# Rotary causal attention block with slot-based mixture of experts

A Trainium2 kernel in raw Bass, and a series of changes to it. Each change is traced through the code, then its result is given.

The kernel takes 8 batch elements through causal attention with a rotary latent key, a residual normalisation and slot routing, then through 16 experts in pairs, then through a combine pass. For a batch element every engine walks the same list from `batch_schedule` and does its own part of each step. Tensor writes into three PSUM ring pairs, `misc` and `ybank`; for a batch element, `filled` and `drained` counts from `fill_count` order the ring fills against their readers, and `misc_filled` and `misc_drained` counts from `misc_count` do so for `misc`. For the rotary part Vector writes the cosine product into `rope` in `latent`, and Pool adds the sine product `rot` in `wqk`, raising `roped` and later `k_low`. Dependent Vector instructions in a norm and in a few other steps are linked by `dve_chain`: each link increments it on completion and waits for the new total.

## The inputs

The reference program's inputs, by name, type and shape:

~~~text
L0_attn_x: float32 [8, 512, 256]
L0_attn_c_attn_w: float32 [768, 256]
L0_attn_c_attn_b: float32 [768]
L0_attn_q2l_w: float32 [32, 16]
L0_attn_q2l_b: float32 [32]
L0_attn_kv2l_w: float32 [32, 16]
L0_attn_kv2l_b: float32 [32]
L0_attn_l2o_w: float32 [16, 32]
L0_attn_l2o_b: float32 [16]
L0_attn_wqk_w: float32 [32, 32]
L0_attn_wqk_b: float32 [32]
L0_attn_cproj_w: float32 [256, 256]
L0_attn_cproj_b: float32 [256]
L0_ffn_norm_g: float32 [256]
L0_ffn_norm_b: float32 [256]
L0_ffn_slot_g: float32 [256]
L0_ffn_slot_b: float32 [256]
L0_ffn_scale: float32 [1]
L0_ffn_slot_embeds: float32 [16, 64, 256]
L0_ffn_Wg: float32 [16, 256, 512]
L0_ffn_bg: float32 [16, 512]
L0_ffn_Wu: float32 [16, 256, 512]
L0_ffn_bu: float32 [16, 512]
L0_ffn_Wd: float32 [16, 512, 256]
L0_ffn_bd: float32 [16, 256]
~~~

## The kernel

This version passes the check below. Parts that the changes do not touch are left out, as marked.

~~~python
import concourse.bass as bass
from concourse import mybir
B, T, C = 8, 512, 256
H, HD, L = 16, 16, 32
E, S, F, DO = 16, 64, 512, 256
P = 128
GH = P // L
G = H // GH
NT = T // P
NC = C // P
NS = E * S // P
NF = F // P
NP = E // 2
TERMS = 3
KS_ROWS = TERMS * L
EPS = 1e-5
SCALE = float(L) ** -0.5
MASKED = -1e30
RSQRT_MAGIC = 1597463007.0
NEWTON = 3
RING = 3
ST_LAG = 13
def batch_schedule():
    steps = [("xT",), ("qk", 0), ("qk", 1), ("v",), ("latent", 0), ("latent", 1), ("wqk", 0), ("wqk", 1)]
    units = 2 * NT * G
    for u in range(units + ST_LAG + 6):
        if u in (2, 10):
            steps.append(("latent", u // 8 + 2))
        if u in (7, 15):
            steps.append(("wqk", u // 8 + 2))
        if u < units:
            steps.append(("max", u // 8, u % 8 // 2, u % 2))
        if u >= 9 and (u - 9) % 8 == 0 and (u - 9) // 8 < G:
            steps.append(("negmax", (u - 9) // 8))
        v = u - ST_LAG
        if 0 <= v < units:
            steps.append(("exp", v // 8, v % 8 // 2, v % 2))
        w = v - 2
        if w >= 0 and w % 2 == 1 and w < units:
            steps.append(("pv", w // 8, w % 8 // 2))
            if w % 8 == 7:
                steps.append(("y", w // 8))
        if v - 5 >= 0 and (v - 5) % 8 == 7 and (v - 5) // 8 < G:
            steps.append(("ynorm", (v - 5) // 8))
    steps += [("ynorm", G - 1)] if ("ynorm", G - 1) not in steps else []
    steps += [("cproj",), ("zT",), ("s1", 0), ("s1", 1), ("c1norm", 0), ("s1", 2), ("c1norm", 1), ("s1", 3),
              ("c1norm", 2), ("s2", 0), ("c1norm", 3), ("s2", 1), ("e2norm", 0), ("c2", 0), ("d", 0),
              ("e2norm", 1), ("s2", 2), ("d", 1), ("c2", 1), ("slots", 0), ("e2norm", 2), ("s2", 3), ("d", 2),
              ("e2norm", 3), ("c2", 2), ("d", 3), ("c2", 3), ("slots", 1)]
    return steps
PAIR_STEPS = ("xT", "qk", "v", "latent", "max", "exp", "cproj", "zT", "s1", "s2", "d", "c2", "slots")
MISC_STEPS = ("wqk", "negmax", "ynorm")
def block_kernel(nc, a, out):
    f32, f32r, bf16, i32 = mybir.dt.float32, mybir.dt.float32r, mybir.dt.bfloat16, mybir.dt.int32
    ALU, ACT, AX = mybir.AluOpType, mybir.ActivationFunctionType, mybir.AxisListType
# ... lines 56 to 58 left out
    PAIRS = len(pair_no)
    FILLS = [len(range(r, PAIRS, RING)) for r in range(RING)]
    x1_dram = nc.dram_tensor("x1_dram", (B, P, NT * C), f32).ap()
    c2_dram = nc.dram_tensor("c2_dram", (B, P, NS * T), f32).ap()
    sl_dram = nc.dram_tensor("sl_dram", (E, P, NC, B, S), f32).ap()
    KB = 1024
    at = [(nc.sbuf_base + 63) // 64 * 64]
    def place(name, shape, dt, offset=None):
        size = 2 if dt == bf16 else 4
        for n in shape[1:]:
            size *= n
        size = (size + 31) // 32 * 32
        base = at[0] if offset is None else offset
        if offset is None:
            at[0] += size
        assert base + size <= nc.sbuf_usable_end, (name, base + size)
        return nc.alloc_sbuf_tensor_at(name, shape, dt, offset=base)
# ... lines 76 to 185 left out
    ring = [nc.alloc_psum_tensor(f"ring{r}", [P, 2, 512], f32) for r in range(RING)]
    misc = nc.alloc_psum_tensor("misc", [P, 512], f32)
    ybank = nc.alloc_psum_tensor("ybank", [P, 512], f32)
# ... lines 189 to 225 left out
    out_ready, out_stored = sem("out_ready"), sem("out_stored")
    def slot(step):
        return pair_no[step] % RING
    def fill_count(b, step, done=1):
        return b * FILLS[slot(step)] + pair_no[step] // RING + done
    def misc_count(b, step, done=1):
        return b * len(misc_no) + misc_no[step] + done
    def bcast(ap, shape):
        return ap.to_broadcast(shape)
    GBD_DVE, BIAS_DVE, SE_NORM_DVE, SE_DVE, SETUP_DVE = 1, 3, 26, 29, 32
    SETUP_ACT, SETUP_PE = NC, 5
    SETUP_LOADS = 16 * (13 + 3 * (P // HD) + 3 * GH)
    SETUP_LOADS2 = 16 * (2 * (P // HD) + GH + H + 1)
    BATCH_CHAIN, COMBINE_CHAIN = 42, 26
    HIGHS = 1 + 2 * NC + 2 * (NS // 2)
# ... lines 241 to 243 left out
    EXPERT_FILLS = len(expert_steps) // RING
    expert_no = {s: n for n, s in enumerate(expert_steps)}
    def eslot(step):
        return expert_no[step] % RING
    def ecount(p, step, done=1):
        return B * FILLS[eslot(step)] + p * EXPERT_FILLS + expert_no[step] // RING + done
    def ccount(q, i, done=1):
        return B * FILLS[i] + NP * EXPERT_FILLS + q + done
    def mm3(dst, lh, ll, rh, rl, first, last):
        nc.tensor.matmul(dst, lh, rh, start=first, stop=False)
        nc.tensor.matmul(dst, ll, rh, start=False, stop=False)
        return nc.tensor.matmul(dst, lh, rl, start=False, stop=last)
    def fp(ap):
        return ap.bitcast(f32)
    def apart(engine):
        engine.sem_inc(waited, 1)
    def repeat(engine, round_, n):
        round_(0)
        with engine.Fori(1, n) as i:
            round_(i)
    with nc.Block() as block:
        @block.sync
        def _(sp):
# ... lines 267 to 301 left out
            def batch(b):
                sp.wait_ge(drained[slot(("slots", 1))], b * FILLS[slot(("slots", 1))])
                apart(sp)
                for i in range(2):
# ... lines 306 to 311 left out
                for st in steps:
                    if st[0] == "wqk":
                        g, src = st[1], stg[st[1] % 2]
                        sp.wait_ge(misc_drained, misc_count(b, st))
                        apart(sp)
                        sp.wait_ge(k_low, b * G + g + 1)
                        apart(sp)
                        for h in range(GH):
# ... lines 320 to 324 left out
                            )):
                                dst, part = qks[n * L:(n + 1) * L, g, h, :, :], src[rows, w, :]
                                sp.dma_start(fp(dst), fp(part)).then_inc(stacked[g], 16)
                    elif st[0] == "negmax":
                        g = st[1]
                        sp.wait_ge(misc_drained, misc_count(b, st))
                        apart(sp)
                        for h in range(GH):
                            sp.dma_start(fp(qks[KS_ROWS:KS_ROWS + 2, g, h, 0, :]),
                                         fp(mts[g % 2][2 * h:2 * h + 2, :])).then_inc(max_placed[g], 16)
                    elif st[0] == "cproj":
                        sp.wait_ge(x1_ready, b + 1)
                        apart(sp)
                        sp.dma_start(x1_dram[b, :, :], x1[:, :, :]).then_inc(x1_stored, 16)
                    elif st[0] == "c2":
                        n = st[1]
                        sp.wait_ge(drained[slot(st)], fill_count(b, st))
                        apart(sp)
                        sp.dma_start(c2_dram[b, :, 2 * n * T:2 * (n + 1) * T], c2s[n % 2][:, :, :]).then_inc(c2_stored[n % 2], 16)
                    elif st[0] == "slots":
                        n = st[1]
                        sp.wait_ge(drained[slot(st)], fill_count(b, st))
                        apart(sp)
                        for d in range(NC):
# ... lines 349 to 371 left out
            def pair(p):
                for i in range(2):
                    sp.wait_ge(w_high, (2 * p + i + 1) * 4)
                    apart(sp)
                    sp.wait_ge(w_low, (2 * p + i + 1) * 3)
                    apart(sp)
                    sp.wait_ge(w_low_pool, 2 * p + i + 1)
                    apart(sp)
                    sp.wait_ge(drained[eslot(("down", i))], ecount(p, ("down", i)))
                    apart(sp)
                    load_expert(p + 1, i)
            repeat(sp, pair, NP - 1)
            def load_batch(b, i):
                sp.dma_start(x1b[i][:, :, :], x1_dram[b, :, :]).then_inc(x1_loaded, 16)
                sp.dma_start(c2[:, :, :], c2_dram[b, :, :]).then_inc(c2_loaded, 16)
# ... lines 387 to 405 left out
            def combine_two(q):
                for i in range(2):
                    combine(q, i, True)
# ... lines 409 to 413 left out
        def _(pool):
            nc.gpsimd.memset(wl[:, :, :], 0.0).then_inc(pool_ready, 1)
            nc.gpsimd.memset(wq[:, :], 0.0).then_inc(pool_ready, 1)
            nc.gpsimd.memset(cw[:, :, :], 0.0).then_inc(pool_ready, 1)
            nc.gpsimd.memset(ident[:, :], 0.0).then_inc(pool_ready, 1)
            nc.gpsimd.memset(identb[:, :], 0.0).then_inc(pool_ready, 1)
            nc.gpsimd.memset(maskb[:, :], 0.0).then_inc(pool_ready, 1)
            nc.gpsimd.memset(pick[:, :], 0.0).then_inc(pool_ready, 1)
            nc.gpsimd.memset(ones[:, :], 1.0).then_inc(pool_ready, 1)
            nc.gpsimd.memset(va[:, :, :, :], 1.0).then_inc(pool_ready, 1)
            nc.gpsimd.memset(ones2[:, :], 1.0).then_inc(pool_ready, 1)
            pool.wait_ge(pool_ready, 10)
            for m in (ident, identb):
                nc.gpsimd.affine_select(out=m[:, :], in_=m[:, :], compare_op=ALU.not_equal, fill=1.0, base=0,
                                        pattern=[[-1, P]], channel_multiplier=1).then_inc(pool_ready, 1)
            nc.gpsimd.affine_select(out=maskb[:, :], in_=maskb[:, :], compare_op=ALU.is_ge, fill=MASKED, base=0,
                                    pattern=[[-1, P]], channel_multiplier=1).then_inc(pool_ready, 1)
            nc.gpsimd.affine_select(out=pick[:, :], in_=pick[:, :], compare_op=ALU.not_equal, fill=1.0, base=-HD,
                                    pattern=[[-L, GH], [0, L]], channel_multiplier=1).then_inc(pool_ready, 1)
            pool.wait_ge(setup_dve, GBD_DVE)
            g3 = gbd[:, :].rearrange("p (h o) -> p h o", o=HD)
            nc.gpsimd.affine_select(out=g3, in_=g3, compare_op=ALU.is_ge, fill=0.0, base=0,
                                    pattern=[[-HD, P // HD], [0, HD]], channel_multiplier=1).then_inc(pool_ready, 1)
            pool.wait_ge(pool_ready, 15)
            nc.gpsimd.affine_select(out=g3, in_=g3, compare_op=ALU.is_ge, fill=0.0, base=HD - 1,
                                    pattern=[[HD, P // HD], [0, HD]], channel_multiplier=-1).then_inc(pool_ready, 1)
            def batch(b):
                last_use = fill_count(b, ("cproj",)) - FILLS[slot(("cproj",))]
                pool.wait_ge(drained[slot(("cproj",))], max(last_use, 0) if isinstance(b, int) else last_use)
                pool.dma_start(x[:, :, :], a["x"][b, :, :].rearrange("(n p) c -> p n c", p=P)).then_inc(x_loaded, 16)
                for st in steps:
                    if st[0] == "wqk":
                        g = st[1]
                        pool.wait_ge(shuffled, b * G + g + 1)
                        nc.gpsimd.tensor_tensor(out=rot[:, :, :], in0=rot[:, :, :], in1=sin2, op=ALU.mult).then_inc(sined, 1)
                        pool.wait_ge(sined, b * G + g + 1)
                        pool.wait_ge(drained[slot(("latent", g))], fill_count(b, ("latent", g)))
                        nc.gpsimd.tensor_tensor(out=rope[:, :, :], in0=rope[:, :, :], in1=rot[:, :, :], op=ALU.add).then_inc(roped, 1)
                        pool.wait_ge(k_high, b * G + g + 1)
                        nc.gpsimd.tensor_tensor(out=stg[g % 2][:, 3, :], in0=rope[:, 1, :], in1=fp(stg[g % 2][:, 2, :]),
                                                op=ALU.subtract).then_inc(k_low, 1)
                    elif st[0] == "exp" and st[3] == 1:
                        g, j = st[1:3]
                        pool.wait_ge(drained[slot(("exp", g, j, 0))], fill_count(b, ("exp", g, j, 0)))
                        pool.wait_ge(drained[slot(st)], fill_count(b, st))
                        apart(pool)
                        m = pt[j % 2][:, :, 0:P]
                        nc.gpsimd.affine_select(out=m, in_=m, compare_op=ALU.is_ge, fill=0.0, base=0,
                                                pattern=[[0, GH], [1, P]], channel_multiplier=-1).then_inc(masked, 1)
                    elif st[0] == "zT":
                        pool.wait_ge(z_high, b + 1)
                        nc.gpsimd.tensor_tensor(out=zl[:, :, :], in0=z[:, :, :], in1=fp(zh[:, :, :]), op=ALU.subtract).then_inc(z_low, 1)
                    elif st[0] == "c1norm":
                        n = st[1]
                        pool.wait_ge(cs_recip, b * NT + n + 1)
                        apart(pool)
                        nc.gpsimd.tensor_scalar(out=c1[:, n, :], in0=c1[:, n, :], scalar1=RCS[:, n:n + 1], scalar2=None,
                                                op0=ALU.mult).then_inc(c1_ready, 1)
            repeat(pool, batch, B)
            def split_low(p, i):
                n = 2 * p + i
                pool.wait_ge(w_high, n * 4 + 3)
                pool.wait_ge(w_loaded[i], (p + 1) * 80)
                nc.gpsimd.tensor_tensor(out=wul[i][:, :, :], in0=wu[i][:, :, :], in1=fp(wuh[i][:, :, :]), op=ALU.subtract).then_inc(w_low_pool, 1)
            def expert(p, i, more):
                if more:
                    split_low(p + i, 1 - i)
                for f in range(NF):
                    n = (2 * p + i) * NF + f
                    pool.wait_ge(hid_high, n + 1)
                    nc.gpsimd.tensor_tensor(out=hl[:, f, :], in0=hid[f % 2][:, :], in1=fp(hh[:, f, :]), op=ALU.subtract).then_inc(hid_low, 1)
            split_low(0, 0)
            def pair(p):
                for i in range(2):
                    expert(p, i, True)
# ... lines 489 to 491 left out
            def combine_two(q):
                for i in range(2):
                    b = 2 * q + i
                    pool.wait_ge(eo_high, b + 1)
                    nc.gpsimd.tensor_tensor(out=eol[i][:, :, :], in0=eo[:, :, b, :], in1=fp(eoh[i][:, :, :]), op=ALU.subtract).then_inc(eo_low, 1)
            repeat(pool, combine_two, B // 2)
        @block.scalar
        def _(act):
# ... lines 500 to 502 left out
            def batch(b):
                for st in steps:
# ... lines 505 to 507 left out
                    if st[0] == "xT":
                        act.wait_ge(full, fill_count(b, st))
                        nc.scalar.activation(xth[:, :, :], tile[:, :, :], ACT.Copy).then_inc(high, 1)
                    elif st[0] == "qk":
                        act.wait_ge(full, fill_count(b, st))
                        for m in range(NC):
                            n = NC * st[1] + m
                            nc.scalar.activation(qth[:, n, :], tile[:, m, :], ACT.Identity, bias=bqk[:, n:n + 1]).then_inc(high, 1)
                    elif st[0] == "latent":
                        g = st[1]
                        act.wait_ge(full, fill_count(b, st))
                        act.wait_ge(shuffled, b * G + g)
                        if g == 0:
# ... lines 521 to 523 left out
                    elif st[0] == "wqk":
                        g = st[1]
                        s = stg[g % 2]
                        act.wait_ge(stacked[(g + 2) % G], (b + (g >= 2)) * 3 * GH * 16)
                        act.wait_ge(roped, b * G + g + 1)
                        nc.scalar.activation(s[:, 2, :], rope[:, 1, :], ACT.Copy).then_inc(k_high, 1)
                        act.wait_ge(misc_filled, misc_count(b, st))
                        nc.scalar.activation(s[:, 1, :], misc[:, :], ACT.Identity, bias=bwq[:, 0:1]).then_inc(q_high, 1)
# ... lines 532 to 536 left out
                    elif st[0] == "exp":
                        g, j, hp = st[1:]
                        n = T - j * P
                        act.wait_ge(full, fill_count(b, st))
                        nc.scalar.activation(pt[j % 2][:, 2 * hp:2 * hp + 2, 0:n], tile[:, :, 0:n], ACT.Exp, scale=SCALE).then_inc(empty, 1)
                    elif st[0] == "y":
# ... lines 543 to 546 left out
                    elif st[0] == "zT":
                        act.wait_ge(z_ready, b + 1)
                        nc.scalar.activation(zh[:, :, :], z[:, :, :], ACT.Copy).then_inc(z_high, 1)
                        act.wait_ge(empty, fill_count(b, st))
                        nc.scalar.activation(xnh[:, :, :], xn[:, :, :], ACT.Copy).then_inc(xn_high, 1)
                    elif st[0] == "s1":
# ... lines 553 to 564 left out
                    elif st[0] == "d":
                        n = st[1]
                        act.wait_ge(full, fill_count(b, st))
                        dst = dh[:, :, n % 2 * 256:n % 2 * 256 + 256].rearrange("p n (k s) -> p k n s", k=2)
                        for k in range(2):
                            nc.scalar.activation(dst[:, k], tile[:, k, :].rearrange("p (n s) -> p n s", n=NT), ACT.Copy).then_inc(high, 1)
                    elif st[0] == "c2":
                        n = st[1]
                        act.wait_ge(full, fill_count(b, st))
                        act.wait_ge(c2_stored[n % 2], (b * 2 + n // 2) * 16)
                        nc.scalar.activation(c2s[n % 2][:, :, :], tile[:, :, :], ACT.Copy).then_inc(empty, 1)
                    elif st[0] == "slots":
                        n = st[1]
                        act.wait_ge(full, fill_count(b, st))
                        act.wait_ge(sl_stored, (b * 2 + n) * NC * 16)
                        for d in range(NC):
# ... lines 581 to 585 left out
            def split_high(p, i, k):
                act.wait_ge(w_loaded[i], (p + 1) * 80)
                if k == 0:
                    act.wait_ge(filled[eslot(("down", i))], ecount(p, ("down", i)) - EXPERT_FILLS)
                nc.scalar.activation(highs[i][k][:, :, :], raw[i][k][:, :, :], ACT.Copy).then_inc(w_high, 1)
            def hid_split(p, i, f):
                if f == 0:
                    before = ecount(p, ("down", 0)) if i else ecount(p, ("down", 1)) - EXPERT_FILLS
                    act.wait_ge(filled[eslot(("down", 1 - i))], before)
                act.wait_ge(drained[eslot(("gu", i, f))], ecount(p, ("gu", i, f)))
                nc.scalar.activation(hh[:, f, :], hid[f % 2][:, :], ACT.Copy).then_inc(hid_high, 1)
            def down_bias(p, i):
                st = ("down", i)
                act.wait_ge(filled[eslot(st)], ecount(p, st))
                if i == 0:
                    act.wait_ge(filled[eslot(("eo", 1))], ecount(p, ("eo", 1)) - EXPERT_FILLS)
                for o in range(NC):
                    done = nc.scalar.activation(dt_[:, o, :, i, :], ring[eslot(st)][:, o, :].rearrange("p (b s) -> p b s", b=B),
                                                ACT.Identity, bias=bias_e[i][:, 2 * NF + o:2 * NF + o + 1])
                done.then_inc(drained[eslot(st)], 1)
# ... lines 606 to 621 left out
            def pair(p):
                for i in range(2):
                    expert(p, i, True)
# ... lines 625 to 627 left out
            def combine_two(q):
                for i in range(2):
                    b = 2 * q + i
                    act.wait_ge(filled[i], ccount(q, i, 0))
                    if i == 0:
                        act.wait_ge(drained[eslot(("eo", 1))], ecount(NP - 1, ("eo", 1)))
                        act.wait_ge(drained[eslot(("eo", 0))], ecount(NP - 1, ("eo", 0)))
                    nc.scalar.activation(eoh[i][:, :, :], eo[:, :, b, :], ACT.Copy).then_inc(eo_high, 1)
                    act.wait_ge(c2_loaded, (b + 1) * 16)
                    for k in range(NS // 2):
                        nc.scalar.activation(c2h[i][:, 2 * k:2 * k + 2, :], c2[:, 2 * k:2 * k + 2, :], ACT.Copy).then_inc(c2_high, 1)
            repeat(act, combine_two, B // 2)
        @block.vector
        def _(dve):
            count = [0]
            def link(ins):
                count[0] += 1
                ins.then_inc(setup_dve, 1)
                dve.wait_ge(setup_dve, count[0])
            def rsqrt(link, var, v, y, t):
                link(nc.vector.tensor_scalar(out=v, in0=var, scalar1=EPS, scalar2=None, op0=ALU.add))
                link(nc.vector.tensor_scalar(out=y.bitcast(i32), in0=v.bitcast(i32), scalar1=-0.5, scalar2=RSQRT_MAGIC, op0=ALU.mult, op1=ALU.add))
                for _ in range(NEWTON):
                    link(nc.vector.scalar_tensor_tensor(out=t, in0=y, scalar=-0.5, in1=y, op0=ALU.mult, op1=ALU.mult))
                    link(nc.vector.tensor_tensor(out=t, in0=t, in1=v, op=ALU.mult))
                    link(nc.vector.scalar_tensor_tensor(out=y, in0=t, scalar=1.5, in1=y, op0=ALU.add, op1=ALU.mult))
# ... lines 654 to 680 left out
                                               op0=ALU.subtract, op1=ALU.mult)
            link(last)
            assert count[0] == SE_NORM_DVE
            link(nc.vector.tensor_scalar(out=sg[:, :], in0=sg[:, :], scalar1=ss[:, 0:1], scalar2=None, op0=ALU.mult))
            link(nc.vector.tensor_scalar(out=sb_[:, :], in0=sb_[:, :], scalar1=ss[:, 0:1], scalar2=None, op0=ALU.mult))
            for c in range(NC):
                dve.wait_ge(setup_pe, 4 + c)
                src = (ring[2], ring[0])[c]
                link(nc.vector.tensor_scalar(out=seT[:, c, :].rearrange("p (k s) -> p k s", k=2), in0=src[:, :, :],
                                             scalar1=sg[:, c:c + 1], scalar2=sb_[:, c:c + 1], op0=ALU.mult, op1=ALU.add))
                assert count[0] == SE_DVE + c
            for c in range(NC):
                dve.wait_ge(setup_act, c + 1)
                link(nc.vector.tensor_tensor(out=sel_[:, c, :], in0=seT[:, c, :], in1=fp(seh[:, c, :]), op=ALU.subtract))
            assert count[0] == SETUP_DVE, count[0]
            def batch(b):
                chain = [0]
                def blink(ins):
                    chain[0] += 1
                    ins.then_inc(dve_chain, 1)
                    dve.wait_ge(dve_chain, b * BATCH_CHAIN + chain[0])
                    apart(dve)
                def norm(src, dst, nmean, n):
                    for k in range(n):
                        last = nc.vector.bn_stats(stats[:, k, :], src[:, k, :])
                    blink(last)
                    for k in range(n):
                        last = nc.vector.bn_aggr(meanvar[:, k, :], stats[:, k, :])
                    blink(last)
                    rsqrt(blink, meanvar[:, 0:n, 1], nv[:, 0:n], ny[:, 0:n], nt_[:, 0:n])
                    for k in range(n):
                        last = nc.vector.tensor_scalar(out=dst[:, k, :], in0=src[:, k, :], scalar1=meanvar[:, k, 0:1],
                                                       scalar2=ny[:, k:k + 1], op0=ALU.subtract, op1=ALU.mult)
                    return last
                for st in steps:
                    if st[0] in PAIR_STEPS:
                        tile = ring[slot(st)]
                        full, empty = filled[slot(st)], drained[slot(st)]
                    if st[0] == "xT":
                        dve.wait_ge(high, b * HIGHS + 1)
                        nc.vector.tensor_tensor(out=xtl[:, :, :], in0=tile[:, :, :], in1=fp(xth[:, :, :]), op=ALU.subtract).then_inc(empty, 1)
                    elif st[0] == "qk":
                        dve.wait_ge(high, b * HIGHS + 1 + NC * (st[1] + 1))
                        for m in range(NC):
                            n = NC * st[1] + m
                            last = nc.vector.scalar_tensor_tensor(out=qtl[:, n, :], in0=tile[:, m, :], scalar=bqk[:, n:n + 1],
                                                                  in1=fp(qth[:, n, :]), op0=ALU.add, op1=ALU.subtract)
                        last.then_inc(empty, 1)
                    elif st[0] == "v":
                        dve.wait_ge(full, fill_count(b, st))
                        for k in range(2):
                            last = nc.vector.tensor_tensor(
                                out=va[:, 2 * k:2 * k + 2, :, 0:HD],
                                in0=tile[:, k, :].rearrange("p (t h o) -> p t h o", t=2, o=HD),
                                in1=bcast(bv[:, :].rearrange("p (h o) -> p h o", o=HD).unsqueeze(1), [P, 2, H, HD]), op=ALU.add)
                        last.then_inc(empty, 1)
                    elif st[0] == "latent":
                        g = st[1]
                        dve.wait_ge(lat_biased, (b * G + g + 1) * 2)
                        dve.wait_ge(roped, b * G + g)
                        apart(dve)
                        nc.vector.stream_shuffle(rot[:, :, :], lat[:, :, :], [i ^ 1 for i in range(L)]).then_inc(shuffled, 1)
                        dve.wait_ge(k_low, b * G + g)
                        if g:
                            dve.wait_ge(misc_filled, misc_count(b, ("wqk", g - 1)))
                        for w in range(2):
                            last = nc.vector.scalar_tensor_tensor(out=rope[:, w, :], in0=tile[:, w, :], scalar=blat[:, w:w + 1],
                                                                  in1=cos[:, :], op0=ALU.add, op1=ALU.mult)
                        last.then_inc(empty, 1)
                    elif st[0] == "wqk":
                        g = st[1]
                        dve.wait_ge(q_high, b * G + g + 1)
                        nc.vector.scalar_tensor_tensor(out=stg[g % 2][:, 0, :], in0=misc[:, :], scalar=bwq[:, 0:1],
                                                       in1=fp(stg[g % 2][:, 1, :]), op0=ALU.add, op1=ALU.subtract).then_inc(misc_drained, 1)
                    elif st[0] == "max":
                        g, i, hp = st[1:]
                        dve.wait_ge(full, fill_count(b, st))
                        nc.vector.tensor_reduce(out=mx[:, g, i, 2 * hp:2 * hp + 2], in_=tile[:, :, 0:(i + 1) * P], axis=AX.X,
                                                op=ALU.max).then_inc(empty, 1)
                    elif st[0] == "negmax":
                        g = st[1]
                        dve.wait_ge(drained[slot(("max", g, NT - 1, 1))], fill_count(b, ("max", g, NT - 1, 1)))
                        dve.wait_ge(drained[slot(("max", g, NT - 1, 0))], fill_count(b, ("max", g, NT - 1, 0)))
                        dve.wait_ge(drained[slot(("max", g, NT - 2, 1))], fill_count(b, ("max", g, NT - 2, 1)))
                        blink(nc.vector.tensor_scalar(out=negmax[:, g, :, :, 0].bitcast(f32r), in0=mx[:, g, :, :], scalar1=-1.0,
                                                      scalar2=None, op0=ALU.mult))
                        nc.vector.scalar_tensor_tensor(out=negmax[:, g, :, :, 1].bitcast(f32r), in0=mx[:, g, :, :], scalar=-1.0,
                                                       in1=negmax[:, g, :, :, 0], op0=ALU.mult, op1=ALU.subtract).then_inc(neg_ready, 1)
                    elif st[0] == "ynorm":
                        g = st[1]
                        dve.wait_ge(misc_filled, misc_count(b, st))
                        nc.vector.reciprocal(rc[:, :], misc[:, :]).then_inc(misc_drained, 1)
                        dve.wait_ge(misc_drained, misc_count(b, st))
                        nc.vector.tensor_tensor(out=yn[:, g, :], in0=ys[:, :], in1=rc[:, :], op=ALU.mult).then_inc(y_normed, 1)
                    elif st[0] == "cproj":
                        dve.wait_ge(full, fill_count(b, st))
                        nc.vector.tensor_tensor(out=x1[:, :, :].rearrange("p (k t) c -> p k (t c)", k=2), in0=tile[:, :, :],
                                                in1=x[:, :, :].rearrange("p (k t) c -> p k (t c)", k=2), op=ALU.add).then_inc(empty, 1)
                        dve.wait_ge(empty, fill_count(b, st))
                        norm(x1, x1, 0, NT).then_inc(x1_ready, 1)
                        dve.wait_ge(x1_ready, b + 1)
                        norm(x1, z, 0, NT).then_inc(z_ready, 1)
                    elif st[0] == "zT":
                        dve.wait_ge(full, fill_count(b, st))
                        for c in range(NC):
                            last = nc.vector.tensor_scalar(out=xn[:, c, :], in0=tile[:, c, :], scalar1=ng[:, c:c + 1], scalar2=nb_[:, c:c + 1],
                                                           op0=ALU.mult, op1=ALU.add)
                        last.then_inc(empty, 1)
                        dve.wait_ge(xn_high, b + 1)
                        nc.vector.tensor_tensor(out=xnl[:, :, :], in0=xn[:, :, :], in1=fp(xnh[:, :, :]), op=ALU.subtract).then_inc(xn_low, 1)
                    elif st[0] == "s1":
                        n = st[1]
                        dve.wait_ge(full, fill_count(b, st))
                        blink(nc.vector.tensor_reduce(out=M1[:, n:n + 1], in_=tile[:, :, :], axis=AX.XY, op=ALU.max))
                        nc.vector.tensor_scalar(out=M1[:, n:n + 1], in0=M1[:, n:n + 1], scalar1=-1.0, scalar2=None, op0=ALU.mult).then_inc(s1_max, 1)
                    elif st[0] == "c1norm":
                        n = st[1]
                        src = ("s1", n)
                        dve.wait_ge(drained[slot(src)], fill_count(b, src))
                        nc.vector.reciprocal(RCS[:, n:n + 1], CS[:, n:n + 1]).then_inc(cs_recip, 1)
                    elif st[0] == "s2":
                        n = st[1]
                        dve.wait_ge(full, fill_count(b, st))
                        m = M2[:, 2 * n:2 * n + 2]
                        blink(nc.vector.tensor_reduce(out=m, in_=tile[:, :, :], axis=AX.X, op=ALU.max))
                        nc.vector.tensor_scalar(out=m, in0=m, scalar1=-1.0, scalar2=None, op0=ALU.mult).then_inc(s2_max, 1)
                    elif st[0] == "e2norm":
                        n = st[1]
                        src = ("s2", n)
                        dve.wait_ge(drained[slot(src)], fill_count(b, src))
                        blink(nc.vector.reciprocal(RES[:, 2 * n:2 * n + 2], ES[:, 2 * n:2 * n + 2]))
                        for k in range(2):
# ... lines 813 to 829 left out
            def split_low(p, i, k):
                dve.wait_ge(w_high, (2 * p + i) * 4 + k + 1)
                nc.vector.tensor_tensor(out=lows[i][k][:, :, :], in0=raw[i][k][:, :, :], in1=fp(highs[i][k][:, :, :]),
                                        op=ALU.subtract).then_inc(w_low, 1)
            def expert(p, i, more):
                for f in range(NF):
# ... lines 836 to 839 left out
                    nc.vector.scalar_tensor_tensor(out=hid[f % 2][:, :], in0=ring[eslot(st)][:, 1, :], scalar=bias_e[i][:, NF + f:NF + f + 1],
                                                   in1=gate[f % 2][:, :], op0=ALU.add, op1=ALU.mult).then_inc(drained[eslot(st)], 1)
                    if more and f != 2:
                        split_low(p + i, 1 - i, f)
                if i == 1:
                    for k in range(2):
                        st = ("eo", k)
                        dve.wait_ge(filled[eslot(st)], ecount(p, st))
                        nc.vector.tensor_copy(eo[:, p, 4 * k:4 * k + 4, :].rearrange("p (k b) o -> p k (b o)", k=2),
                                              ring[eslot(st)][:, :, :]).then_inc(drained[eslot(st)], 1)
            for k in (0, 1, 3):
                split_low(0, 0, k)
            def pair(p):
                for i in range(2):
                    expert(p, i, True)
            repeat(dve, pair, NP - 1)
            expert(NP - 1, 0, True)
            expert(NP - 1, 1, False)
            def combine_two(q):
                chain = [0]
                def clink(ins):
                    chain[0] += 1
                    ins.then_inc(dve_chain, 1)
                    dve.wait_ge(dve_chain, B * BATCH_CHAIN + q * COMBINE_CHAIN + chain[0])
                    apart(dve)
                for i in range(2):
                    b = 2 * q + i
                    for k in range(NS // 2):
                        dve.wait_ge(c2_high, b * (NS // 2) + k + 1)
                        nc.vector.tensor_tensor(out=c2l[i][:, 2 * k:2 * k + 2, :], in0=c2[:, 2 * k:2 * k + 2, :],
                                                in1=fp(c2h[i][:, 2 * k:2 * k + 2, :]), op=ALU.subtract).then_inc(c2_low, 1)
                    dve.wait_ge(filled[i], ccount(q, i))
                    dve.wait_ge(x1_loaded, (b + 1) * 16)
                    dve.wait_ge(out_stored, 2 * q * 16)
                    y = y3[i]
                    nc.vector.tensor_tensor(out=y[:, :, :].rearrange("p (k t) c -> p k (t c)", k=2), in0=ring[i][:, :, :],
                                            in1=x1b[i][:, :, :].rearrange("p (k t) c -> p k (t c)", k=2), op=ALU.add).then_inc(drained[i], 1)
                    dve.wait_ge(drained[i], ccount(q, i))
                    for k in range(NT):
                        last = nc.vector.bn_stats(st3[:, k, :], y[:, k, :])
                    clink(last)
                    for k in range(NT):
                        last = nc.vector.bn_aggr(mv3[:, k, :], st3[:, k, :])
                    clink(last)
                    rsqrt(clink, mv3[:, :, 1], v3[:, :], r3_[:, :], t3[:, :])
                    for k in range(NT):
                        last = nc.vector.tensor_scalar(out=y[:, k, :], in0=y[:, k, :], scalar1=mv3[:, k, 0:1], scalar2=r3_[:, k:k + 1],
                                                       op0=ALU.subtract, op1=ALU.mult)
                    last.then_inc(out_ready, 1)
                assert chain[0] == COMBINE_CHAIN, chain[0]
            repeat(dve, combine_two, B // 2)
        @block.tensor
        def _(pe):
            pe.wait_ge(loaded, SETUP_LOADS)
            nc.tensor.matmul(misc[:, 0:P], kvr[:, :], l2r[:, :], start=True, stop=True).then_inc(setup_pe, 1)
            pe.wait_ge(pool_ready, 16)
            for c in range(NC):
                for m in range(NC):
                    last = nc.tensor.matmul(ring[0][:, c, m * P:(m + 1) * P], wv[:, m, c * P:(c + 1) * P], gbd[:, :], start=True, stop=True)
            last.then_inc(setup_pe, 1)
            pe.wait_ge(setup_dve, BIAS_DVE)
            for m in range(NC):
                dst = ring[1][:, 0, m * P:(m + 1) * P]
# ... lines 903 to 913 left out
            def batch(b):
                for st in steps:
                    if st[0] in PAIR_STEPS:
                        tile = ring[slot(st)]
                        full, empty = filled[slot(st)], drained[slot(st)]
                        pe.wait_ge(empty, fill_count(b, st, 0))
                    elif st[0] in MISC_STEPS:
                        pe.wait_ge(misc_drained, misc_count(b, st, 0))
                    def ready(src):
                        pe.wait_ge(drained[slot(src)], fill_count(b, src))
                    if st[0] == "xT":
                        pe.wait_ge(x_loaded, (b + 1) * 16)
# ... lines 926 to 954 left out
                    elif st[0] == "wqk":
                        pe.wait_ge(roped, b * G + st[1] + 1)
                        nc.tensor.matmul(misc[:, :], wq[:, :], rope[:, 0, :], start=True, stop=True).then_inc(misc_filled, 1)
                    elif st[0] == "max":
                        g, i, hp = st[1:]
# ... lines 960 to 1085 left out
            def pair(p):
                for st in expert_steps:
                    expert_step(p, st)
            repeat(pe, pair, NP)
            def combine_two(q):
                for i in range(2):
                    b = 2 * q + i
                    pe.wait_ge(drained[i], ccount(q, i, 0))
                    pe.wait_ge(c2_low, (b + 1) * (NS // 2))
                    pe.wait_ge(eo_low, b + 1)
                    for t in range(NT):
                        rows = slice(t * P, (t + 1) * P)
                        for n in range(NS):
                            last = mm3(ring[i][:, t // 2, t % 2 * DO:(t % 2 + 1) * DO], c2h[i][:, n, rows], c2l[i][:, n, rows],
                                       eoh[i][:, n, :], eol[i][:, n, :], n == 0, n == NS - 1)
                    last.then_inc(filled[i], 1)
            repeat(pe, combine_two, B // 2)
def kernel(**inputs):
# ... lines 1104 to 1106 left out
    def blocks(v):
        return np.ascontiguousarray(v.reshape(-1, P).T)
# ... lines 1109 to 1112 left out
    arrays = {
        "x": n["x"], "c_attn_w": n["c_attn_w"], "w_attn_t": n["c_attn_w"].T,
        "b_qk": blocks(n["c_attn_b"][0:2 * C]), "b_v": blocks(n["c_attn_b"][2 * C:3 * C]),
        "cos_t": np.tile(np.cos(angle), (GH, 1)), "sin_t": np.tile(np.sin(angle) * sign, (GH, 1)),
# ... lines 1117 to 1125 left out
    aps = {k: nc.dram_tensor(f"in_{k}", v.shape, mybir.dt.from_np(v.dtype), kind="ExternalInput").ap() for k, v in arrays.items()}
    out = nc.dram_tensor("out", (B, T, C), mybir.dt.float32, kind="ExternalOutput").ap()
# ... lines 1128 to 1131 left out
~~~

## The check

Each version is built for the chip and then run in the instruction-level simulator with its race detector on. The run must end, and the outputs must be finite and agree with the reference within bounds. A version can fail by a data race (a PSUM bank conflict among them), a semaphore race, a deadlock, NaN or inf, wrong values, a read of memory that it has not written, or a refusal by the build. The simulator fills memory that was never written with NaN and refuses most reads of bytes that still belong to an earlier tile.

## Change 1, to the kernel above

~~~diff
--- before.py
+++ after.py
@@ -19,9 +19,9 @@
 RSQRT_MAGIC = 1597463007.0
 NEWTON = 3
 RING = 3
-ST_LAG = 13
+ST_LAG = 17
 def batch_schedule():
-    steps = [("xT",), ("qk", 0), ("qk", 1), ("v",), ("latent", 0), ("latent", 1), ("wqk", 0), ("wqk", 1)]
+    steps = [("xT",), ("qk", 0), ("qk", 1), ("v",), ("latent", 0), ("wqk", 0), ("latent", 1), ("wqk", 1)]
     units = 2 * NT * G
     for u in range(units + ST_LAG + 6):
         if u in (2, 10):
@@ -446,12 +446,6 @@
                         g = st[1]
                         pool.wait_ge(shuffled, b * G + g + 1)
                         nc.gpsimd.tensor_tensor(out=rot[:, :, :], in0=rot[:, :, :], in1=sin2, op=ALU.mult).then_inc(sined, 1)
-                        pool.wait_ge(sined, b * G + g + 1)
-                        pool.wait_ge(drained[slot(("latent", g))], fill_count(b, ("latent", g)))
-                        nc.gpsimd.tensor_tensor(out=rope[:, :, :], in0=rope[:, :, :], in1=rot[:, :, :], op=ALU.add).then_inc(roped, 1)
-                        pool.wait_ge(k_high, b * G + g + 1)
-                        nc.gpsimd.tensor_tensor(out=stg[g % 2][:, 3, :], in0=rope[:, 1, :], in1=fp(stg[g % 2][:, 2, :]),
-                                                op=ALU.subtract).then_inc(k_low, 1)
                     elif st[0] == "exp" and st[3] == 1:
                         g, j = st[1:3]
                         pool.wait_ge(drained[slot(("exp", g, j, 0))], fill_count(b, ("exp", g, j, 0)))
@@ -699,11 +693,11 @@
                     chain[0] += 1
                     ins.then_inc(dve_chain, 1)
                     dve.wait_ge(dve_chain, b * BATCH_CHAIN + chain[0])
-                    apart(dve)
                 def norm(src, dst, nmean, n):
                     for k in range(n):
                         last = nc.vector.bn_stats(stats[:, k, :], src[:, k, :])
                     blink(last)
+                    apart(dve)
                     for k in range(n):
                         last = nc.vector.bn_aggr(meanvar[:, k, :], stats[:, k, :])
                     blink(last)
@@ -749,6 +743,12 @@
                         last.then_inc(empty, 1)
                     elif st[0] == "wqk":
                         g = st[1]
+                        dve.wait_ge(sined, b * G + g + 1)
+                        dve.wait_ge(drained[slot(("latent", g))], fill_count(b, ("latent", g)))
+                        nc.vector.tensor_tensor(out=rope[:, :, :], in0=rope[:, :, :], in1=rot[:, :, :], op=ALU.add).then_inc(roped, 1)
+                        dve.wait_ge(k_high, b * G + g + 1)
+                        nc.vector.tensor_tensor(out=stg[g % 2][:, 3, :], in0=rope[:, 1, :], in1=fp(stg[g % 2][:, 2, :]),
+                                                op=ALU.subtract).then_inc(k_low, 1)
                         dve.wait_ge(q_high, b * G + g + 1)
                         nc.vector.scalar_tensor_tensor(out=stg[g % 2][:, 0, :], in0=misc[:, :], scalar=bwq[:, 0:1],
                                                        in1=fp(stg[g % 2][:, 1, :]), op0=ALU.add, op1=ALU.subtract).then_inc(misc_drained, 1)
@@ -861,7 +861,6 @@
                     chain[0] += 1
                     ins.then_inc(dve_chain, 1)
                     dve.wait_ge(dve_chain, B * BATCH_CHAIN + q * COMBINE_CHAIN + chain[0])
-                    apart(dve)
                 for i in range(2):
                     b = 2 * q + i
                     for k in range(NS // 2):
@@ -878,6 +877,7 @@
                     for k in range(NT):
                         last = nc.vector.bn_stats(st3[:, k, :], y[:, k, :])
                     clink(last)
+                    apart(dve)
                     for k in range(NT):
                         last = nc.vector.bn_aggr(mv3[:, k, :], st3[:, k, :])
                     clink(last)
~~~

The change raises `ST_LAG` to 17, puts `("wqk", 0)` before `("latent", 1)`, moves the `rope` add and `k_low` subtraction from gpsimd to vector, and replaces the `apart(dve)` in `blink` and `clink` by one before each `bn_aggr` loop. Two things are to be checked: whether every vector wait on `roped` follows the vector step that supplies its count, and whether the chained vector instructions stay ordered by `dve_chain` waits alone.

The list now reads `("latent", 0)`, `("wqk", 0)`, `("latent", 1)`, `("wqk", 1)`, with latent 2 at u = 2, wqk 2 at u = 7, latent 3 at u = 10 and wqk 3 at u = 15. Vector's latent g waits `dve.wait_ge(roped, b * G + g)`, and each Vector `wqk` adds one, so b*4 + g increments stand ahead of that wait. Inside `wqk` the add needs Pool's `sined` and Vector's own latent drain. Scalar's `k_high` then needs that `roped` and `stacked[(g + 2) % G]`, filled two groups earlier. Each wait follows its supplier.

`blink` and `clink` still attach `then_inc(dve_chain, 1)` and wait for the new total. The Trainium skill, "VectorE: DVE Perf Modes", says a semaphore makes a same-engine read-after-write safe; `apart` only raised `waited`. A norm holds 2 + 11 = 13 links; two norms and four each from `negmax`, `s1`, `s2` and `e2norm` give 42, and `combine_two` gives 26, matching both constants. The larger lag leaves `negmax` at u = 9 + 8g ahead of the first `exp` at 17 + 8g. Its three `drained` waits, on max units 8g + 5 to 8g + 7, still name three different slots, since those pair steps are neighbours or two apart.

Verdict: it passes the check.

Result: the version passed the check.

## Change 2, on top of change 1

~~~diff
--- before.py
+++ after.py
@@ -19,9 +19,9 @@
 RSQRT_MAGIC = 1597463007.0
 NEWTON = 3
 RING = 3
-ST_LAG = 17
+ST_LAG = 11
 def batch_schedule():
-    steps = [("xT",), ("qk", 0), ("qk", 1), ("v",), ("latent", 0), ("wqk", 0), ("latent", 1), ("wqk", 1)]
+    steps = [("xT",), ("qk", 0), ("qk", 1), ("v",), ("latent", 0), ("latent", 1), ("wqk", 0), ("wqk", 1)]
     units = 2 * NT * G
     for u in range(units + ST_LAG + 6):
         if u in (2, 10):
~~~

The change lowers `ST_LAG` from 17 to 11 and places `("latent", 1)` ahead of `("wqk", 0)` in the opening steps. Two things are to be checked: whether `roped` can reach `b * G + 1` before the vector engine must pass its wait in `("latent", 1)`, and whether each group's `negmax` rows are placed in `qks` before its first `exp` step needs them.

In batch 0 Vector completes latent 0, which raises `shuffled` to 1, and goes on to `("latent", 1)`. There it must pass `dve.wait_ge(roped, b * G + g)`, which asks for 1. In the version it starts from, the line that raises `roped` is the `rope` add in Vector's own `wqk` step, and `("wqk", 0)` now stands behind `("latent", 1)` in Vector's stream. `roped` is 0, so Vector waits for an add it can only issue after this wait.

The other engines close in behind it. Scalar passes latent 1, since `shuffled` is 1, and stops in wqk 0 at `act.wait_ge(roped, b * G + g + 1)`. Tensor stops at the same count before the `misc` matmul. Pool has raised `sined` for group 0 and stops in wqk 1, where `shuffled` must be 2; that shuffle sits behind Vector's wait. Sync needs `misc_drained` from wqk 0.

The second place is in order: `negmax` stands at u = 9 + 8g and the first `exp` at 11 + 8g. Neither is reached; every engine is parked.

Verdict: it deadlocks.

Result: the version deadlocked.

~~~text
DeadlockException: Deadlock detected!
simulate(): machine quiescent with 13 timeline(s) still parked — deadlock:
  Core 0: DVE waits for an instruction of its own.
  The program has branches, so an instruction said to be still to come may never run.
  Core 0: DVE is stuck at I-2210 (EventSemaphore, just before kernel.py:736): roped (Sem121) is 0 and must be >= 1. DVE I-2218 (TensorTensor, kernel.py:748) would add 1, but comes 6 instructions after this wait, on the same engine; 7 more instructions would add to it.
  Core 0: PE is stuck at I-3664 (Matmult, kernel.py:957): roped (Sem121) is 0 and must be >= 1. DVE I-2218 (TensorTensor, kernel.py:748) would add 1, but comes 6 instructions after I-2210, where DVE is stuck; 7 more instructions would add to it.
[cut]
~~~

## Change 3, to the kernel above

~~~diff
--- before.py
+++ after.py
@@ -19,9 +19,9 @@
 RSQRT_MAGIC = 1597463007.0
 NEWTON = 3
 RING = 3
-ST_LAG = 13
+ST_LAG = 17
 def batch_schedule():
-    steps = [("xT",), ("qk", 0), ("qk", 1), ("v",), ("latent", 0), ("latent", 1), ("wqk", 0), ("wqk", 1)]
+    steps = [("xT",), ("qk", 0), ("qk", 1), ("v",), ("latent", 0), ("wqk", 0), ("latent", 1), ("wqk", 1)]
     units = 2 * NT * G
     for u in range(units + ST_LAG + 6):
         if u in (2, 10):
~~~

The change raises `ST_LAG` from 13 to 17 and places `("wqk", 0)` before `("latent", 1)` in the opening steps. Two things are to be checked: whether the new order of `latent` and `wqk` lets the waits on `roped`, `k_low` and `misc_filled` be met on every engine, and whether the three `drained` waits in `negmax` cover all writes of `mx` for the group.

Pool's wqk 0 needs `shuffled` at b*4 + 1 and the drain of latent 0, both made by Vector's latent 0. Pool's add raises `roped` to b*4 + 1. On that count Scalar raises `k_high`, Pool `k_low`, Tensor `misc_filled` through its `misc` matmul, then Scalar `q_high`, on which Vector's wqk 0 finishes. None of this uses latent 1, which now comes next and asks for `roped` and `k_low` at b*4 + 1 and for that `misc_filled`. Latent 2 at u = 2 follows wqk 1, and latent 3 at u = 10 follows wqk 2 at u = 7, so each count has its supplier earlier on every engine.

`negmax` of group g waits on the drains of max units 8g + 5, 8g + 6 and 8g + 7. `exp` starts at u = 17, so in groups 0 and 1 these are three neighbouring pair steps and take three slots. In groups 2 and 3 an `exp` stands between them: n, n + 2 and n + 4 modulo 3 again differ. Each increment sits on the `tensor_reduce` writing `mx`, and Tensor refills a slot only after its previous drain, so all eight writes are covered.

Verdict: it passes the check.

Result: the version passed the check.

## Change 4, on top of change 3

~~~diff
--- before.py
+++ after.py
@@ -699,11 +699,11 @@
                     chain[0] += 1
                     ins.then_inc(dve_chain, 1)
                     dve.wait_ge(dve_chain, b * BATCH_CHAIN + chain[0])
-                    apart(dve)
                 def norm(src, dst, nmean, n):
                     for k in range(n):
                         last = nc.vector.bn_stats(stats[:, k, :], src[:, k, :])
                     blink(last)
+                    apart(dve)
                     for k in range(n):
                         last = nc.vector.bn_aggr(meanvar[:, k, :], stats[:, k, :])
                     blink(last)
@@ -749,6 +749,12 @@
                         last.then_inc(empty, 1)
                     elif st[0] == "wqk":
                         g = st[1]
+                        dve.wait_ge(sined, b * G + g + 1)
+                        dve.wait_ge(drained[slot(("latent", g))], fill_count(b, ("latent", g)))
+                        nc.vector.tensor_tensor(out=rope[:, :, :], in0=rope[:, :, :], in1=rot[:, :, :], op=ALU.add).then_inc(roped, 1)
+                        dve.wait_ge(k_high, b * G + g + 1)
+                        nc.vector.tensor_tensor(out=stg[g % 2][:, 3, :], in0=rope[:, 1, :], in1=fp(stg[g % 2][:, 2, :]),
+                                                op=ALU.subtract).then_inc(k_low, 1)
                         dve.wait_ge(q_high, b * G + g + 1)
                         nc.vector.scalar_tensor_tensor(out=stg[g % 2][:, 0, :], in0=misc[:, :], scalar=bwq[:, 0:1],
                                                        in1=fp(stg[g % 2][:, 1, :]), op0=ALU.add, op1=ALU.subtract).then_inc(misc_drained, 1)
@@ -861,7 +867,6 @@
                     chain[0] += 1
                     ins.then_inc(dve_chain, 1)
                     dve.wait_ge(dve_chain, B * BATCH_CHAIN + q * COMBINE_CHAIN + chain[0])
-                    apart(dve)
                 for i in range(2):
                     b = 2 * q + i
                     for k in range(NS // 2):
@@ -878,6 +883,7 @@
                     for k in range(NT):
                         last = nc.vector.bn_stats(st3[:, k, :], y[:, k, :])
                     clink(last)
+                    apart(dve)
                     for k in range(NT):
                         last = nc.vector.bn_aggr(mv3[:, k, :], st3[:, k, :])
                     clink(last)
~~~

The change adds a `rope` add and a `k_low` subtraction to the vector engine's `wqk` step, and moves `apart(dve)` from `blink` and `clink` to just before the `bn_aggr` loops. Two things are to be checked: whether `rope` takes `rot` once per group with `roped` and `k_low` counted as their waiters expect, and whether `dve_chain` waits alone order the remaining chained instructions.

With wqk 0 right behind latent 0, Pool's step in batch 0 multiplies `rot`, raises `sined` to 1, waits for `sined` and for the drain of latent 0, and adds `rot` into `rope` in place. Vector's `wqk` step now carries the same add, and its two waits are the same: `dve.wait_ge(sined, b * G + g + 1)` and `drained[slot(("latent", g))]`. The `sined` count covers Pool only through the multiply, the instruction before Pool's add. Vector's sole earlier wait on `roped`, in latent 0, asks for 0. One event releases both engines, and Vector reads `rope` with no order against Pool's write of it. On a chip `rot` can enter twice.

A second fault lies in the counts: `roped` and `k_low` gain two per group where waiters expect one. It needs an add to finish, so the unordered read is met first.

The chain is intact: `blink` and `clink` keep increment and wait on `dve_chain`, with 42 links per batch and 26 per `combine_two`, and `apart` never contributed to those totals.

Verdict: it fails with a data race.

Result: the version failed with a data race.

~~~text
RaceCondition: Single-core race (core 0)
READ(rope_96) without proper synchronization with prior op WRITE(rope_96) which is Pool instruction #24, but this READ is only synchronized with Pool instructions through #23.
Prior Instruction I-863 :  PL TensorTensor wait:S[drained1]>=2 out=[dt.float32@rope_96_set:[[1024, 128], [1, 1024]]] in=[dt.float32@rope_96_set:[[1024, 128], [1, 1024]], dt.float32@rot_95_set:[[1024, 128], [1, 1024]]] op=AluOpType.add  update:S[roped]++1
Current Instruction I-2250 : DVE TensorTensor wait:S[drained1]>=2 out=[dt.float32@rope_96_set:[[1024, 128], [1, 1024]]] in=[dt.float32@rope_96_set:[[1024, 128], [1, 1024]], dt.float32@rot_95_set:[[1024, 128], [1, 1024]]] op=AluOpType.add  update:S[roped]++1
~~~
